# A change to a kernel

A Trainium2 kernel in raw Bass for eight cores. Each change is traced through the code before it is run; then its result is given, and at the end why.

## The inputs

From the reference program:

~~~python
kernel_name = 'mk_seq_preln_d1_jaxref_1024_e4e988'
~~~

The reference program's inputs, by name, type and shape, before any split over the cores:

~~~text
L0_attn_x: float32 [8, 2048, 1024]
L0_attn_Wq: float32 [1024, 1024]
L0_attn_bq: float32 [1024]
L0_attn_Wk: float32 [1024, 1024]
L0_attn_bk: float32 [1024]
L0_attn_Wv: float32 [1024, 1024]
L0_attn_bv: float32 [1024]
L0_attn_Wo: float32 [1024, 1024]
L0_attn_bo: float32 [1024]
L0_attn_g1: float32 [1024]
L0_attn_be1: float32 [1024]
L0_attn_W1: float32 [1024, 4096]
L0_attn_b1: float32 [4096]
L0_attn_W2: float32 [4096, 1024]
L0_attn_b2: float32 [1024]
L0_attn_g2: float32 [1024]
L0_attn_be2: float32 [1024]
L0_ffn_fast_b: float32 [16, 16]
L0_ffn_w_fc: float32 [4096, 1024]
L0_ffn_w_proj: float32 [1024, 4096]
L0_ffn_u: float32 [4096, 16]
L0_ffn_v: float32 [16, 1024]
L0_ffn_gate: float32 []
~~~

## The kernel

This version passes the check below. Parts that the changes do not touch are left out, as marked.

~~~python
import contextlib
import numpy as np
import concourse.bass as bass
import concourse.mybir as mybir
from concourse.bass_utils import run_bass_kernel_spmd
F32 = mybir.dt.float32
BF16 = mybir.dt.bfloat16
AF = mybir.ActivationFunctionType
ALU = mybir.AluOpType
AX = mybir.AxisListType
S, D, FF, NH, HD = 2048, 1024, 4096, 16, 64
ND, NF, NT = D // 128, FF // 128, S // 128
# ... lines 13 to 17 left out
NR = 4
# ... lines 19 to 29 left out
def slab_turn(n):
    return sum(1 for m in range(n + 1) if slab_buf(m) == slab_buf(n))
def out_index(n):
    return sum(1 for sl in SLABS[:n] if sl[0] != "wq")
STAGES = []
for _kind, _g in [("W1", 0), ("W2", 0), ("W1", 1), ("W2", 1), ("FC", 0), ("PJ", 0),
                  ("W1", 2), ("W2", 2), ("FC", 1), ("PJ", 1), ("W1", 3), ("W2", 3),
                  ("FC", 2), ("PJ", 2), ("FC", 3), ("PJ", 3)]:
    if _kind in ("W1", "FC"):
        STAGES.append((_kind, _g, 0, NF))
    else:
        for _h in range(2):
            STAGES.append((_kind, _g, _h, 16 if _kind == "W2" else 8))
RING0 = [sum(st[3] for st in STAGES[:k]) for k in range(len(STAGES) + 1)]
MAIN0 = [NF * sum(1 for st in STAGES[:k] if st[0] in ("W1", "FC")) for k in range(len(STAGES) + 1)]
HALF0 = [4 * sum(1 for st in STAGES[:k] if st[0] in ("W2", "PJ")) for k in range(len(STAGES) + 1)]
def stage_of(kind, g, h=0):
    return next(k for k, st in enumerate(STAGES) if st[:3] == (kind, g, h))
# ... lines 48 to 53 stand in the diff
    def __init__(self, eng, sem):
        self.eng, self.sem, self.n = eng, sem, 0
    def after(self, ins):
        ins.then_inc(self.sem, 1)
        self.n += 1
        self.eng.wait_ge(self.sem, self.n)
    def mark(self, ins):
        ins.then_inc(self.sem, 1)
# ... lines 62 to 65 left out
def build_program():
    nc = bass.Bass("TRN2", target_bir_lowering=False)
    def ext(name, shape):
        return nc.dram_tensor(name, shape, F32, kind="ExternalInput").ap()
    x_d = ext("x", [S, D])
    wq_d, wk_d, wv_d, wo_d = (ext(n, [D, D]) for n in ("wq", "wk", "wv", "wo"))
    w1t_d = ext("w1t", [NF, 128, ND, 128])
# ... lines 73 to 75 left out
    u_d = ext("u", [FF, 16])
    vw_d = ext("vw", [16, D])
    fbt_d = ext("fbt", [16, 16])
    gate_d = ext("gate", [1, 1])
    ident_d = ext("ident_in", [128, 128])
    b1_d = ext("b1c", [128, NF])
    bias_d = {nm: ext(nm, [D]) for nm in ("bq", "bk", "bv", "bo", "b2", "g1", "be1", "g2", "be2")}
    y_d = nc.dram_tensor("y", [S, D], F32, kind="ExternalOutput").ap()
# ... lines 84 to 90 stand in the diff
    def row(nm):
        return bias_d[nm].unsqueeze(0).partition_broadcast(128)
    with contextlib.ExitStack() as ctx:
        en = ctx.enter_context
        def sem(name):
            return en(nc.semaphore(name))
        T_t = en(nc.sbuf_tensor("T", [128, 16384], F32))
        H_t = en(nc.sbuf_tensor("H", [128, 16384], F32))
        R_t = en(nc.sbuf_tensor("R", [128, 19456], F32))
        ident = en(nc.sbuf_tensor("ident", [128, 128], F32))
        ident_b = en(nc.sbuf_tensor("ident_b", [128, 128], BF16))
        zeros_b = en(nc.sbuf_tensor("zeros_b", [128, 128], BF16))
        b1c = en(nc.sbuf_tensor("b1c_s", [128, NF], F32))
        vfb = en(nc.sbuf_tensor("vfb", [128, ND * 32], BF16))
# ... lines 105 to 125 left out
        def bankb(b):
            return psb[:, b * 1024:(b + 1) * 1024]
        def R(o, n=1024):
            return R_t[:, o:o + n]
# ... lines 130 to 135 left out
        PST = [R(8192), R(9216), R(10240), R(11264)]
        WST = [R(8192), R(9216)]
        WOUT = [Rb(10240), Rb(11264)]
        XS, Kb, Vb, Eb, BK, BV = R(12288), R(14336), R(15360), R(16384), R(17408), R(18432)
        ZHL = Rb(13312)
        QHL = [Rb(13312), Rb(18432)]
        Qb, BQ, KVT = R(12288), R(17408), R(14336)
        PJST = [R(15360, 512), R(15872, 512)]
        Wo = H_t[:, 0:8192]
        M_h, M_l = Hb[:, 16384:24576], Hb[:, 24576:32768]
        XO = [R(14336), R(12288)]
        PO = [R(16384), R(17408)]
        QN = R(9216)
        BO, G1, BE1 = (H_t[:, 4096 + 1024 * j:5120 + 1024 * j] for j in range(3))
# ... lines 150 to 156 stand in the diff
        PJ2 = [R(12288), R(18432)]
        PH0 = [R(8192 + 512 * t, 512) for t in range(4)]
        PH1 = [R(10240 + 512 * t, 512) for t in range(4)]
        ZH = [Rb(8192 + 512 * t, 512) for t in range(4)]
        ZL = [Rb(10240 + 512 * t, 512) for t in range(4)]
        X2 = [R(12288), R(18432)]
        ZT = R(13312)
        PIECE = [R(14336, 512), R(14848, 512), R(16384, 512)]
        TMP = [R(15360, 512), R(15872, 512)]
        RTMP = R(16896, 512)
# ... lines 167 to 186 left out
        q_hi, q_lo, bq_in, bq_ok = sem("q_hi"), sem("q_lo"), sem("bq_in"), sem("bq_ok")
# ... lines 188 to 190 left out
        o_mm, p_ev, a_var, a_rs, a_ok, a_hi, a_lo = (
            sem("o_mm"), sem("p_ev"), sem("a_var"), sem("a_rs"), sem("a_ok"), sem("a_hi"),
            sem("a_lo"))
        a_out = [sem("a_out0"), sem("a_out1")]
        ring_in = [sem(f"ring_in{j}") for j in range(NR)]
        pe_step, tmp_ok, hp, half_ev = sem("pe_step"), sem("tmp_ok"), sem("hp"), sem("half_ev")
        frow_in, u_in, scr_out, scr_in, spj_ok = (sem("frow_in"), sem("u_in"), sem("scr_out"),
                                                  sem("scr_in"), sem("spj_ok"))
        fs_in, fc_abs, fc_tern, fc_tr, fc_ot = ([sem("fs_in0"), sem("fs_in1")], sem("fc_abs"),
                                                sem("fc_tern"), sem("fc_tr"), sem("fc_ot"))
        fcs_out = [sem("fcs_out0"), sem("fcs_out1")]
        pj_in, pj_tern, pj_tr, pj_ot = ([sem("pj_in0"), sem("pj_in1")], sem("pj_tern"),
                                        sem("pj_tr"), sem("pj_ot"))
        pjs_out = [sem("pjs_out0"), sem("pjs_out1")]
        us_ok, u_tr, u_ev, ut_out = sem("us_ok"), sem("u_tr"), sem("u_ev"), sem("ut_out")
        pc_in = [sem(f"pc_in{j}") for j in range(3)]
        y_out = [sem(f"y_out{j}") for j in range(3)]
        l_x_in, x1_out = [sem("l_x_in0"), sem("l_x_in1")], [sem("x1_out0"), sem("x1_out1")]
        l_xb, l_v1, l_rs1, l_x1, l_v2, l_rs2, l_z, l_zh, l_zl = (
            sem("l_xb"), sem("l_v1"), sem("l_rs1"), sem("l_x1"), sem("l_v2"), sem("l_rs2"),
            sem("l_z"), sem("l_zh"), sem("l_zl"))
        t2_mm, t2_ok, y_tile = sem("t2_mm"), sem("t2_ok"), sem("y_tile")
        dve_own, act_own, pool_own = sem("dve_own"), sem("act_own"), sem("pool_own")
        def wait_tile(eng, j):
            eng.wait_ge(td[j % 2], sum(16 if m < NT else 32 for m in range(2 - j % 2, j + 1, 2)))
# ... lines 216 to 232 left out
        def prog_sync(sy):
            def load_x(s):
                sy.dma_start(out=XS, in_=x_d[s * 128:(s + 1) * 128, :]).then_inc(x_in, 16)
            def load_slab(n):
                kind, i, _ = SLABS[n]
                if kind == "w1":
                    src = w1t_d[i].rearrange("p k f -> p (k f)")
                elif kind == "wq":
                    src = wq_d[i * 128:(i + 1) * 128, :]
                else:
                    src = w2_d[i * 128:(i + 1) * 128, :]
# ... lines 244 to 317 left out
            for s in range(NT):
# ... lines 319 to 322 left out
                if s == 12:
                    sy.wait_ge(m_mm, 2 * ND)
                    for nm, dst in (("bo", BO), ("g1", G1), ("be1", BE1)):
                        sy.dma_start(out=dst, in_=row(nm)).then_inc(orow_in, 16)
# ... lines 327 to 333 left out
            def load_ring(n):
                kind, h, i = ring_src[n]
                b = n % NR
                if kind == "W1":
                    src, dst = w1s_d[i], RINGb[b]
                elif kind == "W2":
                    src, dst = w2s_d[h, i].rearrange("p a l c -> p (a l c)"), RINGb[b]
# ... lines 341 to 347 stand in the diff
            sy.dma_start(out=BE2, in_=row("be2")).then_inc(frow_in, 16)
            sy.dma_start(out=B2, in_=row("b2")).then_inc(frow_in, 16)
            for s in range(NT):
                slabs_of(2 * NT + s)
                if s + 2 < NT:
                    sy.wait_ge(p_ev, 2 * (s + 1))
# ... lines 354 to 363 left out
                if s == 12:
                    for b in range(2):
                        sy.wait_ge(wo_out[b], 16 * (NF // 2))
                    for n in range(NR):
                        load_ring(n)
            def load_fc(i):
                if i >= 2:
                    sy.wait_ge(fc_tern, i - 1)
                sy.dma_start(out=FST[i % 2], in_=wfc_d[i * 128:(i + 1) * 128, :]
                             ).then_inc(fs_in[i % 2], 16)
            def store_fc(i):
                sy.wait_ge(fc_ot, i + 1)
                sy.dma_start(out=fcs_d[i, :, 0:1024], in_=OUTT[i % 2]).then_inc(fcs_out[i % 2], 16)
            def load_pj(m):
                if m >= 2:
                    sy.wait_ge(pj_tern, m - 1)
                j, q = m // 4, m % 4
                sy.dma_start(out=PJ2[m % 2],
                             in_=wpj_d[j * 128:(j + 1) * 128, q * 1024:(q + 1) * 1024]
                             ).then_inc(pj_in[m % 2], 16)
# ... lines 384 to 397 stand in the diff
                    if n + NR < RING0[-1]:
                        nk = ring_src[n + NR][0]
                        if nk == "W2" and n + NR == RING0[1]:
                            wait_all_slabs(sy)
                        if nk == "FC" and n + NR == RING0[stage_of("FC", 0)]:
                            for b in range(2):
                                sy.wait_ge(fcs_out[b], 16 * NF // 2)
# ... lines 405 to 435 stand in the diff
                        wait_tile(sy, j - 2)
                        sy.wait_ge(l_zl, lt + 1)
                        for l, z in enumerate((ZH[lt % 4], ZL[lt % 4])):
# ... lines 439 to 446 stand in the diff
                            sy.dma_start(out=fcs_d[4 * qd:4 * qd + 4, :, 1024:1152]
                                         .transpose([1, 0, 2]),
                                         in_=UT.rearrange("p (i c) -> p i c", i=4)
                                         ).then_inc(ut_out, 16)
        def prog_pe(t):
            def transposes(j, src, b_hi=4, b_lo=5):
                hi, lo = src
                if j:
                    t.wait_ge(te_hi, j)
                for c in range(ND):
                    ins = t.transpose(bankb(b_hi)[:, c * 128:(c + 1) * 128],
                                      hi[:, c * 128:(c + 1) * 128], ident_b[:])
                ins.then_inc(tr_hi, 1)
                if j:
                    t.wait_ge(te_lo, j)
                for c in range(ND):
                    ins = t.transpose(bankb(b_lo)[:, c * 128:(c + 1) * 128],
                                      lo[:, c * 128:(c + 1) * 128], ident_b[:])
                ins.then_inc(tr_lo, 1)
            def both(buf):
                return buf[:, 0:1024], buf[:, 1024:2048]
            def project(s, b, j, wh, wl):
                ts = slice(s * 128, (s + 1) * 128)
                cols = slice(j * 512, (j + 1) * 512)
                for pi, (l, w) in enumerate(((0, wh), (1, wh), (0, wl))):
                    for k in range(ND):
                        ins = t.matmul(bank(b), T4[:, l, k, ts], wslab(w, k)[:, cols],
# ... lines 474 to 476 left out
            def kv_product(s):
                t.wait_ge(kq_n, s + 1)
                t.wait_ge(v_ev, 2 * (s + 1))
                for p in range(ND):
                    ins = t.matmul(bank(6 + p // 4)[:, (p % 4) * 128:(p % 4 + 1) * 128],
                                   Vb[:, p * 128:(p + 1) * 128], Kb[:, p * 128:(p + 1) * 128],
                                   start=False, stop=(s == NT - 1), skip_group_check=True)
                ins.then_inc(kv_mm, 1)
            def project_first(b, wh, wl, m0, done):
                for k in range(ND):
                    t.wait_ge(pw_split, m0 + k + 1)
                    for j in range(2):
                        cols = slice(j * 512, (j + 1) * 512)
                        for pi, (l, w) in enumerate(((0, wh), (1, wh), (0, wl))):
                            ins = t.matmul(bank(b + j), T4[:, l, k, 0:128], wslab(w, k)[:, cols],
                                           start=(pi == 0 and k == 0),
                                           stop=(pi == 2 and k == ND - 1))
                        if k == ND - 1:
                            ins.then_inc(done, 1)
# ... lines 496 to 499 left out
            for s in range(NT):
# ... lines 501 to 519 left out
                if s == 0:
                    t.wait_ge(par_in, 16 * 4)
                    for c in range(ND):
                        ins = t.matmul(bank(6)[:, c * 16:(c + 1) * 16],
                                       Eb[0:16, c * 128:(c + 1) * 128], fbt[:],
                                       start=True, stop=True)
                    ins.then_inc(vfb_mm, 1)
# ... lines 527 to 532 left out
            for s in range(NT):
# ... lines 534 to 541 left out
                if s >= 2:
                    t.wait_ge(q_hi, s - 1)
                    t.wait_ge(q_lo, s - 1)
# ... lines 545 to 557 left out
            for s in range(NT):
                t.wait_ge(te_hi, s + 2)
                t.wait_ge(te_lo, s + 2)
                for j in range(2):
                    if s < 2:
                        t.wait_ge(kq_ev, 2 * NT + 2 * (NT - 2 + s) + j + 1)
                    else:
                        t.wait_ge(p_ev, 2 * (s - 2) + j + 1)
                    project(s, 2 * (s % 2) + j, j, M_h, M_l).then_inc(o_mm, 1)
                if s < 2:
                    t.wait_ge(q_hi, NT - 2 + s + 1)
                    t.wait_ge(q_lo, NT - 2 + s + 1)
# ... lines 570 to 573 left out
            for k, (kind, g, h, ns) in enumerate(STAGES):
                base, other = 4 * (k % 2), 4 * ((k + 1) % 2)
                gcols = slice(g * GS, (g + 1) * GS)
                if k == len(STAGES) - 1:
                    ns -= NR
                for i in range(ns):
                    n = RING0[k] + i
                    slot = RINGb[n % NR]
                    if kind in ("W1", "FC"):
                        w = MAIN0[k] + i
                        b = base + i % 3
                        if i >= 3:
                            t.wait_ge(tmp_ok, w - 2)
                        elif k == 0:
                            t.wait_ge(p_ev, 2 * (NT - 2) + i + 1)
                        else:
# ... lines 590 to 597 stand in the diff
                                t.wait_ge(te_lo, NT + 1 + 4 * g + 4)
                            else:
                                wait_z1(t, g)
                        t.wait_ge(ring_in[n % NR], 16 * (n // NR + 1))
                        if kind == "W1":
                            for pi, (wl, l) in enumerate(((0, 0), (0, 1), (1, 0))):
                                for c in range(ND):
                                    o = wl * 1024 + c * 128
                                    ins = t.matmul(bank(b), slot[:, o:o + 128],
# ... lines 607 to 609 left out
                        else:
                            for l in range(2):
                                for c in range(ND):
                                    t.matmul(bank(b), slot[:, c * 128:(c + 1) * 128],
                                             T4[:, l, c, gcols], start=(l == 0 and c == 0),
                                             stop=False)
                            ins = t.matmul(bank(b), slot[0:96, 1024:1152], T2[0:96, :],
                                           start=False, stop=True)
                        ins.then_inc(pe_step, 1)
                    else:
                        t.wait_ge(ring_in[n % NR], 16 * (n // NR + 1))
                        per = 2 if kind == "W2" else 4
                        for e in range(per):
                            hi_i = i * per + e
                            if h == 0:
                                t.wait_ge(hp, MAIN0[k - 1] + hi_i + 1)
                            for tt in range(4):
                                if hi_i == 0:
                                    if h == 1:
# ... lines 629 to 643 stand in the diff
                                tk = slice(tt * 128, (tt + 1) * 128)
                                st_, sp_ = hi_i == 0, hi_i == NF - 1
                                hh, hl = h_pair(hi_i, 0)[:, tk], h_pair(hi_i, 1)[:, tk]
                                if kind == "W2":
                                    wh = slot[:, e * 1024:e * 1024 + 512]
                                    wl = slot[:, e * 1024 + 512:e * 1024 + 1024]
                                    t.matmul(bank(b), hh, wh, start=st_, stop=False)
# ... lines 651 to 657 stand in the diff
                    if k == 0 and i in (2, 4):
                        s = NT - 2 + i // 2 - 1
# ... lines 660 to 693 stand in the diff
                        if qd:
                            t.wait_ge(u_ev, qd)
                        else:
                            t.wait_ge(half_ev, HALF0[1] + 4)
                        for ii in range(4):
                            ins = t.transpose(bankb(7)[0:96, ii * 128:(ii + 1) * 128],
                                              UST[:, ii * 96:(ii + 1) * 96], ident_b[:])
                        ins.then_inc(u_tr, 1)
                    if k in T2_STAGE and i == t2_slot(kind):
                        zg = T2_STAGE[k]
                        t.wait_ge(half_ev, HALF0[k - 1] + 1)
                        wait_z1(t, zg)
                        zc = slice(zg * GS, (zg + 1) * GS)
                        for l in range(2):
                            for c in range(ND):
                                ins = t.matmul(bank(other)[0:32, :], vfb[:, c * 32:(c + 1) * 32],
                                               T4[:, l, c, zc], start=(l == 0 and c == 0),
                                               stop=(l == 1 and c == ND - 1))
                        ins.then_inc(t2_mm, 1)
            n0 = RING0[-1] - NR
            for n in range(n0, n0 + NR):
                t.wait_ge(ring_in[n % NR], 16 * (n // NR + 1))
            for tt in range(4):
# ... lines 717 to 723 stand in the diff
                                   stop=(hi_i == NF - 1))
                ins.then_inc(y_tile, 1)
        def prog_act(a):
            st = Steps(a, act_own)
            def t_lo(j, s, b=5):
                a.wait_ge(tr_lo, j + 1)
                a.copy(T4[:, 1, :, s * 128:(s + 1) * 128],
                       bankb(b).rearrange("p (c t) -> p c t", c=ND)).then_inc(te_lo, 1)
            def z_affine(s):
# ... lines 733 to 738 left out
                elif s:
                    wait_tile(a, s - 1)
                a.copy(ZHL[:, 0:1024], XS).then_inc(z_hi, 1)
            def p_hi(m):
                a.wait_ge(pw_in[m % 4], 16 * (m // 4 + 1))
                w = wv_h if m < ND else wk_h
                a.copy(wslab(w, m % ND), PST[m % 4]).then_inc(pw_hi, 1)
            def slab_hi(n):
                kind, i, _ = SLABS[n]
                a.wait_ge(ws_in[slab_buf(n)], 16 * slab_turn(n))
                if kind == "wq":
                    dst = wslab(wq_h, i)
                else:
# ... lines 752 to 755 left out
                    dst = WOUT[o % 2][:, 0:1024]
                a.copy(dst, WST[slab_buf(n)]).then_inc(ws_hi, 1)
# ... lines 758 to 773 left out
            a.copy(ident_b[:], ident[:]).then_inc(idb_ok, 1)
# ... lines 775 to 804 left out
            for s in range(NT):
# ... lines 806 to 830 left out
                a.copy(QHL[s % 2][:, 0:1024], QN).then_inc(q_hi, 1)
                pj_abs(4 * s + 2)
                pj_abs(4 * s + 3)
            for s in range(NT):
                slabs_of(2 * NT + s)
                t_lo(NT + 1 + s - 2, (s - 2) % NT)
                a.wait_ge(a_ok, s + 1)
                a.wait_ge(tr_lo, NT + s)
                a.copy(QHL[s % 2][:, 0:1024], PO[s % 2]).then_inc(a_hi, 1)
            def fc_scale(i):
                a.wait_ge(fs_in[i % 2], 16 * (i // 2 + 1))
                if i == 0:
                    a.wait_ge(a_out[0], 16 * (NT // 2))
                else:
                    a.wait_ge(fc_tern, i)
                for c in range(2):
                    if c:
                        a.wait_ge(fc_abs, 2 * i + 1)
                    a.activation(RTMP, FST[i % 2][:, c * 512:(c + 1) * 512], AF.Abs,
                                 accum_out=fsum[:, c:c + 1]).then_inc(fc_abs, 1)
            def fc_out(i):
                a.wait_ge(fc_tr, i + 1)
                if i >= 2:
# ... lines 854 to 872 stand in the diff
                        src = bank(base + i % 3)
                        a.wait_ge(pe_step, RING0[k] + i + 1)
                        if kind == "W1":
                            if w >= 2:
                                a.wait_ge(hp, w - 1)
                            a.activation(TMP[w % 2], src, AF.Gelu, bias=b1c[:, i:i + 1]
                                         ).then_inc(tmp_ok, 1)
                        else:
                            a.wait_ge(tmp_ok, w)
# ... lines 882 to 902 stand in the diff
                        if qd:
                            a.wait_ge(ut_out, 16 * qd)
                        a.copy(UT[0:96, :], bankb(7)[0:96, 0:512]).then_inc(u_ev, 1)
                    if k in LN_STAGE and i % 8 == 5:
                        lt = 4 * LN_STAGE[k] + i // 8
                        a.wait_ge(l_z, lt + 1)
                        a.copy(ZH[i // 8], ZT).then_inc(l_zh, 1)
        def prog_dve(v):
            st = Steps(v, dve_own)
            def t_hi(j, s, b=4):
                v.wait_ge(tr_hi, j + 1)
                v.tensor_copy(T4[:, 0, :, s * 128:(s + 1) * 128],
                              bankb(b).rearrange("p (c t) -> p c t", c=ND)).then_inc(te_hi, 1)
# ... lines 916 to 926 left out
            def p_lo(m):
                v.wait_ge(pw_hi, m + 1)
                wh, wl = (wv_h, wv_l) if m < ND else (wk_h, wk_l)
# ... lines 930 to 1011 left out
            for s in range(NT):
# ... lines 1013 to 1023 left out
                if s == 2:
                    v.wait_ge(kvt_ok, 1)
                    for p in range(ND):
                        src = bank(6 + p // 4)[:, (p % 4) * 128:(p % 4 + 1) * 128]
# ... lines 1028 to 1045 left out
                if s:
                    v.wait_ge(q_lo, s)
# ... lines 1048 to 1061 left out
            for s in range(NT):
# ... lines 1063 to 1067 left out
                for j in range(2):
                    cols = slice(j * 512, (j + 1) * 512)
                    v.wait_ge(o_mm, 2 * s + j + 1)
                    v.scalar_tensor_tensor(P[:, cols], bank(2 * (s % 2) + j), nmr0[:, s:s + 1],
                                           XO[s % 2][:, cols], ALU.add, ALU.add
                                           ).then_inc(p_ev, 1)
                    v.wait_ge(p_ev, 2 * s + j + 1)
# ... lines 1075 to 1095 left out
            def ternary(w, sc, dst, done):
                st.after(v.tensor_scalar(nthr, sc, -0.5, None, ALU.mult))
                st.after(v.tensor_scalar(GT, w, 2.0, sc, ALU.mult, ALU.is_gt))
                v.scalar_tensor_tensor(dst, w, nthr, GT, ALU.is_lt, ALU.subtract).then_inc(done, 1)
            def fc_ternary(i):
                v.wait_ge(fc_abs, 2 * (i + 1))
                sc = sc_fc[:, i:i + 1]
                st.after(v.tensor_tensor(fadd, fsum[:, 0:1], fsum[:, 1:2], ALU.add))
                st.after(v.tensor_scalar(sc, fadd, INV_D, 1e-5, ALU.mult, ALU.max))
                if i >= 2:
                    v.wait_ge(fc_tr, i - 1)
                elif i == 0:
                    wait_all_slabs(v)
                    v.wait_ge(a_out[1], 16 * (NT // 2))
                ternary(FST[i % 2], sc, TERN[i % 2], fc_tern)
            def pj_ternary(m):
                v.wait_ge(pj_in[m % 2], 16 * (m // 2 + 1))
                if m:
# ... lines 1114 to 1121 stand in the diff
                q = HALF0[k] + t
                dst = (PH0 if h == 0 else PH1)[t]
                v.wait_ge(pe_step, RING0[k] + ns)
                v.wait_ge(pc_in[q % 3], 16 * (q // 3 + 1))
                if g:
                    wait_tile(v, NT + 4 * (g - 1) + t)
                v.tensor_tensor(dst, bank(4 * (k % 2) + t), PIECE[q % 3], ALU.add
                                ).then_inc(half_ev, 1)
                v.wait_ge(half_ev, q + 1)
                st.after(v.tensor_tensor(dst, dst, B2[:, h * 512:(h + 1) * 512], ALU.add))
                return v.bn_stats(bnh[:, 6 * t:6 * t + 6] if h == 0 else bn6[:, 6:12], dst)
            def pj_half(k, t):
                kind, g, h, ns = STAGES[k]
                q = HALF0[k] + t
                if k == len(STAGES) - 1:
                    v.wait_ge(y_tile, t + 1)
                else:
                    v.wait_ge(pe_step, RING0[k] + ns)
# ... lines 1140 to 1143 left out
                v.tensor_tensor(PIECE[q % 3], tmp, PIECE[q % 3], ALU.add).then_inc(half_ev, 1)
            def ln_step(k, i):
                g, t, part = LN_STAGE[k], i // 8, i % 8
                lt = 4 * g + t
# ... lines 1148 to 1159 left out
                elif part == 2:
                    v.wait_ge(l_rs1, lt + 1)
                    v.wait_ge(l_xb, lt + 1)
# ... lines 1163 to 1166 left out
                    v.wait_ge(l_x1, 2 * lt + 2)
# ... lines 1168 to 1171 left out
                elif part == 4:
                    v.wait_ge(l_rs2, lt + 1)
                    if lt:
                        v.wait_ge(l_zh, lt)
                    v.tensor_scalar(ZT, X, mv2[:, 0:1], rs, ALU.subtract, ALU.mult
                                    ).then_inc(l_z, 1)
                elif part == 6:
                    v.wait_ge(l_zh, lt + 1)
                    v.wait_ge(l_z, lt + 1)
                    v.tensor_tensor(ZL[t], ZT, ZH[t], ALU.subtract).then_inc(l_zl, 1)
            def u_stack(qd):
                UF3 = UF.rearrange("p (i r) -> p i r", r=16)
                if qd == 0:
                    v.wait_ge(u_in, 16)
# ... lines 1186 to 1188 left out
                    st.after(v.tensor_tensor(UF3, UF3,
                                             gs_fc.unsqueeze(2).broadcast_to([128, NF, 16]),
                                             ALU.mult))
                else:
                    v.wait_ge(u_tr, qd)
# ... lines 1194 to 1201 left out
            for k, (kind, g, h, ns) in enumerate(STAGES):
                other = 4 * ((k + 1) % 2)
                if kind in ("W2", "PJ") and h == 1:
                    for tt in range(4):
                        if kind == "W2":
                            st.after(w2_half(k - 1, tt))
                        else:
                            if tt == 0 and k == stage_of("PJ", 0, 1):
# ... lines 1210 to 1228 stand in the diff
                        if k == 3 and i % 4 == 1:
                            u_stack(i // 4)
                    if k in T2_STAGE and i == t2_slot(kind):
                        v.wait_ge(t2_mm, T2_STAGE[k] + 1)
                        st.after(v.tensor_copy(T2[0:32, :], bank(other)[0:32, :]))
# ... lines 1234 to 1236 left out
                    if kind in ("W1", "FC"):
                        w = MAIN0[k] + i
                        v.wait_ge(tmp_ok, w + 1)
# ... lines 1240 to 1242 left out
            for tt in range(4):
                pj_half(len(STAGES) - 1, tt)
        def prog_pool(gp):
            st = Steps(gp, pool_own)
            gp.wait_ge(consts, 1)
            def rstd_z(s):
                gp.wait_ge(z_var, s + 1)
                st.after(gp.tensor_tensor(rstd0[:, s:s + 1], veps, half_pow[:, 0:1], ALU.pow))
# ... lines 1251 to 1256 left out
            for s in range(NT):
                gp.wait_ge(a_var, s + 1)
                gp.tensor_tensor(rs, veps, half_pow[:, 0:1], ALU.pow).then_inc(a_rs, 1)
                gp.wait_ge(a_ok, s + 1)
                gp.dma_start(out=a_d[s * 128:(s + 1) * 128, :], in_=PO[s % 2]
                             ).then_inc(a_out[s % 2], 16)
            def load_piece(q):
                kind, g, h, t = PIECES[q]
                if q >= 3:
                    if PIECES[q - 3][0] == "W2":
                        gp.wait_ge(half_ev, q - 2)
                    else:
                        gp.wait_ge(y_out[q % 3], 16 * y_stores_before(q, q % 3))
                lt = 4 * g + t
                rows = slice(lt * 128, (lt + 1) * 128)
                if kind == "W2":
                    src = a_d
                else:
                    src = x1_d
                    gp.wait_ge(x1_out[lt % 2], 16 * (lt // 2 + 1))
                gp.dma_start(out=PIECE[q % 3], in_=src[rows, h * 512:(h + 1) * 512]
                             ).then_inc(pc_in[q % 3], 16)
            def store_y(q):
                kind, g, h, t = PIECES[q]
                lt = 4 * g + t
                gp.wait_ge(half_ev, q + 1)
                gp.dma_start(out=y_d[lt * 128:(lt + 1) * 128, h * 512:(h + 1) * 512],
                             in_=PIECE[q % 3]).then_inc(y_out[q % 3], 16)
            def load_x2(lt):
                if lt >= 2:
                    gp.wait_ge(x1_out[lt % 2], 16 * (lt // 2))
                    gp.wait_ge(l_z, lt - 1)
                gp.dma_start(out=X2[lt % 2], in_=x_d[lt * 128:(lt + 1) * 128, :]
                             ).then_inc(l_x_in[lt % 2], 16)
            def ln_tile(lt):
                gp.wait_ge(l_x_in[lt % 2], 16 * (lt // 2 + 1))
                gp.tensor_tensor(X2[lt % 2], X2[lt % 2], BE2, ALU.add).then_inc(l_xb, 1)
                gp.wait_ge(l_v1, lt + 1)
                gp.tensor_tensor(rs, veps, half_pow[:, 0:1], ALU.pow).then_inc(l_rs1, 1)
                gp.wait_ge(l_x1, 2 * lt + 2)
                gp.dma_start(out=x1_d[lt * 128:(lt + 1) * 128, :], in_=X2[lt % 2]
                             ).then_inc(x1_out[lt % 2], 16)
                gp.wait_ge(l_v2, lt + 1)
                gp.tensor_tensor(rs, veps, half_pow[:, 0:1], ALU.pow).then_inc(l_rs2, 1)
            for b in range(2):
                gp.wait_ge(a_out[b], 16 * (NT // 2))
            gp.wait_ge(frow_in, 48)
            for q in range(3):
                load_piece(q)
            NP = len(PIECES)
            for k, (kind, g, h, ns) in enumerate(STAGES):
                if kind == "W2" and h == 1:
                    for t in range(4):
# ... lines 1310 to 1322 stand in the diff
                        ln_tile(lt)
                if kind == "PJ" and h == 1:
                    for t in range(4):
                        q = HALF0[k - 1] + t
                        store_y(q)
                        if t:
                            load_piece(q + 2)
                if k in YEV_STAGE:
                    for t in range(4):
                        q = HALF0[k - 1] + t
# ... lines 1333 to 1335 left out
                    q = HALF0[k - 1] + 3
                    if q + 3 < NP:
                        load_piece(q + 3)
            for t in range(4):
                q = HALF0[len(STAGES) - 1] + t
# ... lines 1341 to 1343 left out
            for b in range(3):
                gp.wait_ge(y_out[b], 16 * y_stores_before(NP, b))
# ... lines 1346 to 1379 left out
~~~

## The check

Each version is built for the chip and then run in the instruction-level simulator with its race detector on. The run must end, and the outputs must be finite and agree with the reference within bounds. A version can fail by a data race, a semaphore race, a deadlock, NaN or inf, wrong values, a read of memory that it has not written, or a refusal by the build. The simulator fills memory that was never written with NaN and refuses most reads of bytes that still belong to an earlier tile.

## Change 1, to the kernel above

~~~diff
--- before.py
+++ after.py
@@ -48,6 +48,18 @@
 LN_STAGE = {stage_of("W2", g, 1) + 1: g for g in range(G)}
 T2_STAGE = {k + 2: g for k, g in LN_STAGE.items()}
 YEV_STAGE = {stage_of("PJ", g, 1) + 1: g for g in range(G)}
+FC_STEPS = ([(0, i) for i in range(6, 32, 2)] + [(1, i) for i in (0, 1, 2, 3, 4, 5, 6, 8, 10, 12, 14)]
+            + [(2, i) for i in range(0, 16, 2)])
+FC_BEFORE = [sum(1 for st in FC_STEPS if st[0] < k) for k in range(4)]
+def fc_slab(k, i):
+    return FC_STEPS.index((k, i)) if (k, i) in FC_STEPS else None
+PJ_STAGE = stage_of("W2", 1, 0)
+def pj_slab(k, i):
+    return 16 * (k - PJ_STAGE) + i if k in (PJ_STAGE, PJ_STAGE + 1) else None
+def fc_bank(m):
+    return (6, 2, 4)[FC_STEPS[m][0]] + m % 2
+def pj_bank(m):
+    return (6 if m < 16 else 2) + m % 2
 def t2_slot(kind):
     return 6 if kind == "W2" else 3
 class Steps:
@@ -84,7 +96,7 @@
     w1s_d = nc.dram_tensor("w1s", [NF, 128, 2048], BF16).ap()
     w2s_d = nc.dram_tensor("w2s", [2, NF // 2, 128, 2, 2, 512], BF16).ap()
     fcs_d = nc.dram_tensor("fcs", [NF, 128, 1152], BF16).ap()
-    pjs_d = nc.dram_tensor("pjs", [2, NF // 4, 128, 4, 512], BF16).ap()
+    pjs_d = nc.dram_tensor("pjs", [2, NF // 4, 128, 4, 4, 128], BF16).ap()
     a_d = nc.dram_tensor("a_res", [S, D], F32).ap()
     x1_d = nc.dram_tensor("x1_res", [S, D], F32).ap()
     scr_d = nc.dram_tensor("sc_row", [D], F32).ap()
@@ -150,7 +162,7 @@
         RINGb = [Rb(1024 * j) for j in range(NR)]
         G2, BE2, B2, SCROW = R(4096), R(5120), R(6144), R(7168)
         UF, UT, UST = R(16896, 512), Rb(17920, 256), Rb(17664, 192)
-        FST = [R(8192), R(9216)]
+        FST = [R(12288), R(18432)]
         TERN = [Rb(10240, 512), Rb(10752, 512)]
         OUTT = [Rb(11264, 512), Rb(11776, 512)]
         GT = Rb(17664, 512)
@@ -341,7 +353,7 @@
                 elif kind == "FC":
                     src, dst = fcs_d[i], RINGb[b][:, 0:1152]
                 else:
-                    src, dst = pjs_d[h, i].rearrange("p a c -> p (a c)"), RINGb[b]
+                    src, dst = pjs_d[h, i].rearrange("p j a c -> p (j a c)"), RINGb[b]
                 sy.dma_start(out=dst, in_=src).then_inc(ring_in[b], 16)
             sy.wait_ge(kq_mm, 4 * NT)
             sy.dma_start(out=G2, in_=row("g2")).then_inc(frow_in, 16)
@@ -384,14 +396,11 @@
             def store_pj(m):
                 sy.wait_ge(pj_ot, m + 1)
                 j, q = m // 4, m % 4
-                for e in range(2):
-                    sy.dma_start(out=pjs_d[j // 4, 2 * q + e, :, :,
-                                           (j % 4) * 128:(j % 4 + 1) * 128],
-                                 in_=OUTT[m % 2][:, e * 512:(e + 1) * 512]
-                                 .rearrange("p (a c) -> p a c", a=4)).then_inc(pjs_out[m % 2], 16)
+                sy.dma_start(out=pjs_d[j // 4, 2 * q:2 * q + 2, :, j % 4].transpose([1, 0, 2, 3]),
+                             in_=OUTT[m % 2].rearrange("p (e a c) -> p e a c", e=2, a=4)
+                             ).then_inc(pjs_out[m % 2], 16)
+            sy.wait_ge(p_ev, 2 * NT)
             load_fc(0)
-            sy.wait_ge(q_lo, NT)
-            load_fc(1)
             for k, (kind, g, h, ns) in enumerate(STAGES):
                 for i in range(ns):
                     n = RING0[k] + i
@@ -405,31 +414,38 @@
                             sy.wait_ge(ut_out, 16 * 8)
                         if nk == "PJ" and n + NR == RING0[stage_of("PJ", 0)]:
                             for b in range(2):
-                                sy.wait_ge(pjs_out[b], 32 * 16)
+                                sy.wait_ge(pjs_out[b], 16 * 16)
                         sy.wait_ge(pe_step, n + 1)
                         load_ring(n + NR)
-                    if k == 0:
-                        if i + 2 < NF:
-                            load_fc(i + 2)
-                        if i == 10:
-                            sy.wait_ge(p_ev, 2 * NT)
+                    m = fc_slab(k, i)
+                    if m is not None:
+                        if m == 0:
                             sy.wait_ge(tr_lo, 2 * NT + 1)
+                            load_fc(1)
+                        elif m + 1 < NF:
+                            load_fc(m + 1)
+                        if m:
+                            store_fc(m - 1)
+                    if k == 2 and i == 15:
+                        store_fc(NF - 1)
+                        sy.wait_ge(fc_abs, 2 * NF)
+                        sy.dma_start(out=UF.rearrange("p (i r) -> p i r", r=16),
+                                     in_=u_d.rearrange("(i p) r -> i p r", p=128)
+                                     .transpose([1, 0, 2])).then_inc(u_in, 16)
+                    m = pj_slab(k, i)
+                    if m is not None:
+                        if m == 0:
+                            sy.wait_ge(l_z, 4)
+                            for b in range(2):
+                                sy.wait_ge(x1_out[b], 16 * 2)
                             load_pj(0)
                             load_pj(1)
-                        if i:
-                            store_fc(i - 1)
-                    if k in (1, 2):
-                        m = i if k == 1 else 16 + i
-                        if m == 0:
-                            store_fc(NF - 1)
-                            sy.wait_ge(fc_abs, 2 * NF)
-                            sy.dma_start(out=UF.rearrange("p (i r) -> p i r", r=16),
-                                         in_=u_d.rearrange("(i p) r -> i p r", p=128)
-                                         .transpose([1, 0, 2])).then_inc(u_in, 16)
                         if m + 2 < 32:
                             load_pj(m + 2)
                         if m:
                             store_pj(m - 1)
+                    if k == PJ_STAGE + 2 and i == 0:
+                        store_pj(31)
                     if k in LN_STAGE and i % 8 == 7:
                         lt = 4 * LN_STAGE[k] + i // 8
                         j = NT + lt
@@ -439,8 +455,6 @@
                             sy.dma_start(out=T4[:, l, :, lt * 128:(lt + 1) * 128], in_=z,
                                          transpose=True).then_inc(td[j % 2], 16)
                     if k == 3:
-                        if i == 0:
-                            store_pj(31)
                         if i % 4 == 3:
                             qd = i // 4
                             sy.wait_ge(u_ev, qd + 1)
@@ -590,8 +604,10 @@
                             t.wait_ge(half_ev, HALF0[k - 2] + i + 1)
                             if k - 1 in T2_STAGE:
                                 t.wait_ge(t2_ok, T2_STAGE[k - 1] + 1)
-                            if k == 3 and i < 2:
-                                t.wait_ge(pj_ot, 31 + (1 if i else 0))
+                            if k == 3:
+                                t.wait_ge(fc_ot, NF)
+                            if k == PJ_STAGE + 2:
+                                t.wait_ge(pj_ot, 32)
                         if i == 0:
                             if kind == "W1":
                                 t.wait_ge(te_hi, NT + 1 + 4 * g + 4)
@@ -629,15 +645,15 @@
                                         if tt == 0:
                                             t.wait_ge(tmp_ok, MAIN0[k])
                                         if tt == 2 and k == 2:
+                                            t.wait_ge(fc_ot, FC_BEFORE[2])
+                                        if tt == 2 and k == PJ_STAGE + 1:
                                             t.wait_ge(pj_ot, 16)
-                                        if tt == 3 and k == 5:
-                                            t.wait_ge(u_ev, 8)
                                     elif k == 1:
                                         if tt == 0:
                                             t.wait_ge(te_hi, 2 * NT + 1)
                                             t.wait_ge(te_lo, 2 * NT + 1)
                                         if tt == 2:
-                                            t.wait_ge(fc_ot, NF)
+                                            t.wait_ge(fc_ot, FC_BEFORE[1])
                                     elif k >= 3:
                                         t.wait_ge(half_ev, HALF0[k - 2] + tt + 1)
                                 b = base + tt
@@ -651,7 +667,7 @@
                                     t.matmul(bank(b), hl, wh, start=False, stop=False)
                                     ins = t.matmul(bank(b), hh, wl, start=False, stop=sp_)
                                 else:
-                                    wh = slot[:, e * 512:(e + 1) * 512]
+                                    wh = slot.rearrange("p (j a c) -> p a j c", j=4, a=4)[:, e]
                                     t.matmul(bank(b), hh, wh, start=st_, stop=False)
                                     ins = t.matmul(bank(b), hl, wh, start=False, stop=sp_)
                         ins.then_inc(pe_step, 1)
@@ -660,34 +676,36 @@
                         t.wait_ge(a_hi, s + 1)
                         t.wait_ge(a_lo, s + 1)
                         transposes(NT + 1 + s, both(QHL[s % 2]))
-                    if k == 0:
-                        for m in ([i - 1] if i < NF - 1 else [i - 1, i]):
-                            if m >= 0:
-                                t.wait_ge(fc_tern, m + 1)
-                                if m >= 2:
-                                    t.wait_ge(fc_ot, m - 1)
-                                for c in range(ND):
-                                    ins = t.transpose(bankb(6 + m % 2)[:, c * 128:(c + 1) * 128],
-                                                      TERN[m % 2][:, c * 128:(c + 1) * 128],
-                                                      ident_b[:])
-                                ins.then_inc(fc_tr, 1)
-                    if k in (1, 2):
-                        m0 = i if k == 1 else 16 + i
-                        for m in ([m0 - 1] if i < 15 else [m0 - 1, m0]):
-                            if m >= 0 and not (k == 2 and i == 0):
-                                b = (2 if k == 1 else 4) + m % 2
-                                t.wait_ge(pj_tern, m + 1)
-                                if m >= 2:
-                                    t.wait_ge(pj_ot, m - 1)
-                                if m in (0, 1):
-                                    t.wait_ge(tmp_ok, MAIN0[1])
-                                if m in (16, 17):
-                                    t.wait_ge(half_ev, m % 2 + 1)
-                                for c in range(ND):
-                                    ins = t.transpose(bankb(b)[:, c * 128:(c + 1) * 128],
-                                                      TERN[m % 2][:, c * 128:(c + 1) * 128],
-                                                      ident_b[:])
-                                ins.then_inc(pj_tr, 1)
+                    m = fc_slab(k, i - 1) if i else None
+                    if m is not None:
+                        t.wait_ge(fc_tern, m + 1)
+                        if m >= 2:
+                            t.wait_ge(fc_ot, m - 1)
+                        if m == FC_BEFORE[1]:
+                            t.wait_ge(tmp_ok, MAIN0[1])
+                        if m == FC_BEFORE[2]:
+                            t.wait_ge(half_ev, 2)
+                        for c in range(ND):
+                            ins = t.transpose(bankb(fc_bank(m))[:, c * 128:(c + 1) * 128],
+                                              TERN[m % 2][:, c * 128:(c + 1) * 128],
+                                              ident_b[:])
+                        ins.then_inc(fc_tr, 1)
+                    m0 = pj_slab(k, i)
+                    if m0 is not None:
+                        for m in [m0 - 1] * (i > 0) + [m0] * (i == 15):
+                            t.wait_ge(pj_tern, m + 1)
+                            if m >= 2:
+                                t.wait_ge(pj_ot, m - 1)
+                            if m == 0:
+                                t.wait_ge(tmp_ok, MAIN0[PJ_STAGE])
+                                t.wait_ge(u_ev, 8)
+                            if m == 16:
+                                t.wait_ge(half_ev, HALF0[PJ_STAGE] + 4)
+                            for c in range(ND):
+                                ins = t.transpose(bankb(pj_bank(m))[:, c * 128:(c + 1) * 128],
+                                                  TERN[m % 2][:, c * 128:(c + 1) * 128],
+                                                  ident_b[:])
+                            ins.then_inc(pj_tr, 1)
                     if k == 3 and i % 4 == 2:
                         qd = i // 4
                         t.wait_ge(us_ok, qd + 1)
@@ -717,7 +735,8 @@
                 tk = slice(tt * 128, (tt + 1) * 128)
                 for i in range(4 * NR):
                     hi_i = NF - 4 * NR + i
-                    wh = RINGb[(n0 + i // 4) % NR][:, (i % 4) * 512:(i % 4 + 1) * 512]
+                    wh = RINGb[(n0 + i // 4) % NR].rearrange("p (j a c) -> p a j c", j=4,
+                                                             a=4)[:, i % 4]
                     b = 4 * ((len(STAGES) - 1) % 2) + tt
                     t.matmul(bank(b), h_pair(hi_i, 0)[:, tk], wh, start=False, stop=False)
                     ins = t.matmul(bank(b), h_pair(hi_i, 1)[:, tk], wh, start=False,
@@ -854,19 +873,17 @@
                     a.wait_ge(fcs_out[i % 2], 16 * (i // 2))
                 else:
                     wait_all_slabs(a)
-                a.copy(OUTT[i % 2], bankb(6 + i % 2)).then_inc(fc_ot, 1)
+                a.copy(OUTT[i % 2], bankb(fc_bank(i))).then_inc(fc_ot, 1)
             def pj_out(m):
                 a.wait_ge(pj_tr, m + 1)
                 if m >= 2:
-                    a.wait_ge(pjs_out[m % 2], 32 * (m // 2))
+                    a.wait_ge(pjs_out[m % 2], 16 * (m // 2))
                 else:
                     a.wait_ge(fcs_out[m % 2], 16 * NF // 2)
-                a.copy(OUTT[m % 2], bankb((2 if m < 16 else 4) + m % 2)).then_inc(pj_ot, 1)
+                a.copy(OUTT[m % 2], bankb(pj_bank(m))).then_inc(pj_ot, 1)
             a.preload_act_table_set("gelu_and_others")
             for k, (kind, g, h, ns) in enumerate(STAGES):
                 base, other = 4 * (k % 2), 4 * ((k + 1) % 2)
-                if k == 0:
-                    fc_scale(0)
                 for i in range(ns):
                     if kind in ("W1", "FC"):
                         w = MAIN0[k] + i
@@ -882,21 +899,17 @@
                             st.after(a.activation(RTMP, src, AF.Relu, scale=scn_fc[:, i:i + 1]))
                             a.wait_ge(hp, w - 1)
                             a.activation(TMP[w % 2], RTMP, AF.Square).then_inc(tmp_ok, 1)
-                    if k == 0:
-                        if i + 1 < NF:
-                            fc_scale(i + 1)
-                        if i:
-                            fc_out(i - 1)
-                        if i in (2, 4):
-                            s = NT - 2 + i // 2 - 1
-                            t_lo(NT + 1 + s, s)
-                        if i == NF - 1:
-                            fc_out(i)
-                    if k in (1, 2):
-                        m0 = i if k == 1 else 16 + i
-                        for m in ([m0 - 1] if i < 15 else [m0 - 1, m0]):
-                            if m >= 0 and not (k == 2 and i == 0):
-                                pj_out(m)
+                    if k == 0 and i in (2, 4):
+                        s = NT - 2 + i // 2 - 1
+                        t_lo(NT + 1 + s, s)
+                    if fc_slab(k, i) is not None:
+                        fc_scale(fc_slab(k, i))
+                    if i and fc_slab(k, i - 1) is not None:
+                        fc_out(fc_slab(k, i - 1))
+                    m0 = pj_slab(k, i)
+                    if m0 is not None:
+                        for m in [m0 - 1] * (i > 0) + [m0] * (i == 15):
+                            pj_out(m)
                     if k == 3 and i % 4 == 2:
                         qd = i // 4
                         a.wait_ge(u_tr, qd + 1)
@@ -1114,8 +1127,11 @@
                     v.wait_ge(pj_tern, m)
                 if m >= 2:
                     v.wait_ge(pj_tr, m - 1)
-                else:
-                    v.wait_ge(fc_tr, NF)
+                elif m == 0:
+                    wait_tile(v, NT + 2)
+                    wait_tile(v, NT + 3)
+                    v.wait_ge(u_tr, 8)
+                    v.wait_ge(ut_out, 16 * 8)
                 ternary(PJ2[m % 2], sc_pj[:, m // 4:m // 4 + 1], TERN[m % 2], pj_tern)
             def w2_half(k, t):
                 kind, g, h, ns = STAGES[k]
@@ -1210,19 +1226,22 @@
                                 v.wait_ge(scr_in, 16)
                             pj_half(k - 1, tt)
                 for i in range(ns):
-                    if k == 0:
-                        fc_ternary(i)
-                        if i in (2, 4):
-                            s = NT - 2 + i // 2 - 1
-                            t_hi(NT + 1 + s, s)
-                    if k in (1, 2):
-                        pj_ternary(i if k == 1 else 16 + i)
+                    if k == 0 and i in (2, 4):
+                        s = NT - 2 + i // 2 - 1
+                        t_hi(NT + 1 + s, s)
+                    if fc_slab(k, i) is not None:
+                        fc_ternary(fc_slab(k, i))
+                    if pj_slab(k, i) is not None:
+                        pj_ternary(pj_slab(k, i))
                     if k in YEV_STAGE and i in (0, 2, 4, 6):
                         pj_half(k - 1, i // 2)
                     if k in LN_STAGE:
                         if k == 3 and i == 0:
                             for b in range(2):
-                                v.wait_ge(pjs_out[b], 32 * 16)
+                                v.wait_ge(fcs_out[b], 16 * NF // 2)
+                        if k == PJ_STAGE + 2 and i == 0:
+                            for b in range(2):
+                                v.wait_ge(pjs_out[b], 16 * 16)
                         ln_step(k, i)
                         if k == 3 and i == 0:
                             v.memset(UT[96:128, :], 0.0)
@@ -1310,13 +1329,16 @@
                         q = HALF0[k - 1] + t
                         load_piece(q + 3)
                 if k == 3:
-                    gp.wait_ge(pj_tern, 32)
+                    gp.wait_ge(fc_tern, NF)
                     load_x2(0)
                     load_x2(1)
+                if k == PJ_STAGE + 2:
+                    gp.wait_ge(pj_tern, 32)
+                    load_x2(4)
                 if k in LN_STAGE:
                     for t in range(4):
                         lt = 4 * LN_STAGE[k] + t
-                        if lt >= 1 and lt + 1 < NT and lt + 1 >= 2:
+                        if lt >= 1 and lt + 1 < NT and lt + 1 != 4:
                             load_x2(lt + 1)
                         q = HALF0[k - 1] + t
                         load_piece(q + 3)
~~~

### Trace

1. Hunks in order.
   - FC_STEPS, FC_BEFORE, fc_slab, pj_slab, fc_bank and pj_bank are new helpers.
   - `pjs_d` becomes [2, 8, 128, 4, 4, 128].
   - FST moves to R(12288), R(18432), shared with PJ2 and X2.
   - The PJ ring source view is renamed.
   - Sync: one DMA per `store_pj`, counts of 16, `load_fc(0)` after `p_ev`, new slots for FC and PJ slabs, and UF loaded at k=2.
   - PE: new bank waits, a strided `wh`, moved transposes (banks 6/7, 2/3, 4/5; then 6/7, 2/3).
   - ACT and DVE: moved slab work, with LN waits at k=3 and k=6.
   - Pool: `load_x2(4)` moves to k=6.

2. Numbers. Stages are 0 W1, 1-2 W2, 3 W1, 4-5 W2, 6 FC, 7-8 PJ. So PJ_STAGE=4, LN_STAGE has 3, 6, 12, 18, and T2_STAGE starts at 5. FC_STEPS has 13+11+8=32 entries and FC_BEFORE=[0,13,24,32]. HALF0[1..6]=0,4,8,8,12,16. Every step (k,i) has an i+1 in its stage: the last are (0,30), (1,14), (2,14), transposed at i=31, 15, 15. All 32 slabs are covered.

3. FST at R(12288) overlaps XO[1]. Could `load_fc(0)` overwrite a live residual? `sy.wait_ge(p_ev, 2 * NT)` precedes it, and p_ev counts the adds that read XO. FST[1] covers QHL[1]. Its last reader is transpose j=NT+1+15, which brings tr_lo to 2*NT+1, the value awaited before `load_fc(1)`.

4. Does that early `p_ev` wait block the ring? Ring entries 0 to 3 are loaded at s=12. The last p_ev needs o_mm of s=15, which PE issues before stage 0. The tr_lo wait comes at (0,6), after PE's transposes at i=2 and 4, whose ring entry 4 is loaded at sync step 0. No cycle shows there.

5. FC pipeline, first trip: at (0,6) ACT scales slab 0 after `a_out[0]`, since RTMP lies in PO[0]. DVE waits all slabs and `a_out[1]` before GT and TERN. PE transposes into bank 6 at i=7 and ACT copies it out there. Sync at (0,8) calls `load_fc(2)` (fc_tern 1) and `store_fc(0)` (fc_ot 1). Middle trip m=14 at (1,1): the load was issued at (1,0) after fc_tern 13; DVE needs fc_tr 13, which came at (0,31). PE at i=1 transposes 13, needing fc_tern 14 and fc_ot 12. Last, m=31 at (2,14): sync stores 30, then at (2,15) stores 31. Each wait names earlier work, so the chain advances.

6. FC banks. Stage 0 matmuls use 0 to 2, slabs 6 and 7. Stage 1 uses 4 to 7 and waits fc_ot 13 at tt=2, before banks 6 and 7. Slabs 13 to 23 use banks 2 and 3 after tmp_ok 32. Stage 2 waits fc_ot 24 at tt=2. Slabs 24 to 31 use 4 and 5 after half_ev 2, which are the drains of those two banks. Stage 3 waits `fc_ot, NF` before banks 4 to 6. No bank is open to two engines.

7. Does PH0 or PH1 hit slab buffers? `w2_half(1,t)` in stage 2 writes PH0 at 8192 to 10240, which FST no longer holds. PH1 covers 10240 to 12288, TERN and OUTT; DVE waits `fcs_out` 16*16 on both parities at k=3, i=0. That count is 16 stores per parity, all complete.

8. X2 and FST share bytes: Pool's `gp.wait_ge(fc_tern, NF)` precedes `load_x2(0)` and `load_x2(1)`. UF shares RTMP and is loaded after fc_abs 64; DVE waits u_in in `u_stack` at k=3, i=1, later than (2,15). The memset of UT follows GT's last use on the same DVE queue after the fcs_out wait.

9. PJ buffers at k=4. PJ2 overlays X2: sync waits l_z 4 and x1_out 32 on each parity, meaning all reads for lt 0 to 3 are over. Pool's new condition loads 2 and 3 in stage 3 and skips 4, so nobody loads X2 in between. TERN covers ZL of group 0; `wait_tile` for NT+2 and NT+3 covers both parities of the transposing DMAs. OUTT follows through pj_tern and pj_tr. GT over UST and UT waits u_tr 8 and ut_out 128.

10. PJ trips. m=0: loads 0 and 1, then 2 after pj_tern 1. m=1: store 0 after pj_ot 1, from PE's transpose at i=1. ACT's m=2 waits pjs_out[0]=16, that store. At i=15 PE does 14 and 15. At (5,0) DVE first runs `w2_half(4,*)`, then ternary 16, which needs pj_tr 15. Sync's load 18 waits pj_tern 17; store 15 follows. Store 31 is at (6,0). Could (6,0) jam, DVE waiting there for pjs_out 256? PE's step 0 needs half_ev 9, t2_ok 1 and pj_ot 32, all produced in stage 5, so sync passes pe_step and stores. It closes.

11. PJ banks. Slabs 0 to 15 use 6 and 7 after tmp_ok 64 and u_ev 8, which also replaces the removed u_ev wait of k=5. Stage 5 waits pj_ot 16 at tt=2. Slabs 16 to 31 use 2 and 3 after half_ev 12; the T2 product uses bank 0. Stage 6 waits pj_ot 32 before its banks, and stage 8's bank 3 follows later on PE.

12. Pool at k=6 waits pj_tern 32, then loads 4; lt=4 loads 5 under the same wait. The stage 5 ternaries do not need it. PH1 of group 1 sits behind pjs_out 256.

13. New layout. The store view is [2,128,4,128] transposed to [128,2,4,128], equal to OUTT's (e a c) = 2*4*128 = 1024. Block e*4+a of quarter q is FF tile 8q+4e+a, in ring entry 2q+e. The reader `"p (j a c) -> p a j c"`, `[:, e]`, yields [128,4,128] with step 512 in j: columns j*128+c, 512 in all, hi_i = 4i+e. The tail uses the same view. The values match. The partition stays in dim 0, the form the Trainium skill requires of SBUF operands. Is the shape against a 2-D bank refused? The Trainium skill limits the output to 512 columns, which holds. Whether the builder compares ranks cannot be read here.

14. Left-out lines hide `wait_z1`, parts of `ln_step` and where the FC scale columns are derived; the printed `u_stack` runs at k=3, after slab 31. Nothing printed contradicts the new order. The riskiest access is the load of PJ2 over X2 at (4,0), closed by `sy.wait_ge(l_z, 4)` with the x1_out waits. The forecast is a pass, with leftover risk in the rank of the strided matmul operand.

Verdict before the run: it passes the check (chance of passing: 81 in 100).

### Result

The version passed the check.

## Why change 1 passed

A near version deadlocked:

~~~text
DeadlockException: Deadlock detected!
simulate(): machine quiescent with 5 timeline(s) still parked — deadlock:
  Core 0: SP waits for PE, PE waits for DVE, DVE waits for ACT, ACT waits for SP.
  Core 0: SP is stuck at I-576 (EventSemaphore, just before kernel.py:355): pe_step (Sem171) is 4 and must be >= 5. PE I-6056 (Matmult, kernel.py:622) would add 1, but comes 34 instructions after I-6022, where PE is stuck; 439 more instructions would add to it.
[cut]
~~~

From that version to this one (the hunks that bear on the fault; 4 others are left out):

~~~diff
--- before.py
+++ after.py
@@ -49,12 +49,14 @@
 T2_STAGE = {k + 2: g for k, g in LN_STAGE.items()}
 YEV_STAGE = {stage_of("PJ", g, 1) + 1: g for g in range(G)}
+FC_STEPS = ([(0, i) for i in range(6, 32, 2)] + [(1, i) for i in (0, 1, 2, 3, 4, 5, 6, 8, 10, 12, 14)]
+            + [(2, i) for i in range(0, 16, 2)])
+FC_BEFORE = [sum(1 for st in FC_STEPS if st[0] < k) for k in range(4)]
 def fc_slab(k, i):
-    n = RING0[k] + i
-    return n // 2 if k <= 2 and n % 2 == 0 else None
+    return FC_STEPS.index((k, i)) if (k, i) in FC_STEPS else None
 PJ_STAGE = stage_of("W2", 1, 0)
 def pj_slab(k, i):
     return 16 * (k - PJ_STAGE) + i if k in (PJ_STAGE, PJ_STAGE + 1) else None
 def fc_bank(m):
-    return (6, 2, 4)[0 if m < 16 else 1 if m < 24 else 2] + m % 2
+    return (6, 2, 4)[FC_STEPS[m][0]] + m % 2
 def pj_bank(m):
     return (6 if m < 16 else 2) + m % 2
@@ -418,10 +420,8 @@
                     m = fc_slab(k, i)
                     if m is not None:
-                        if m == 2:
+                        if m == 0:
                             sy.wait_ge(tr_lo, 2 * NT + 1)
                             load_fc(1)
-                            load_fc(2)
-                            load_fc(3)
-                        elif 2 < m and m + 1 < NF:
+                        elif m + 1 < NF:
                             load_fc(m + 1)
                         if m:
~~~

The place most likely to break was where `load_fc(1)` falls. FST[1], at R(18432), lies over QHL[1], so that load waits `sy.wait_ge(tr_lo, 2 * NT + 1)`. PE reaches that count only at the transposes of step (0,4).

The near version gave slab 1 to step (0,2), but loaded it in sync step 4, after `sy.wait_ge(pe_step, n + 1)` had asked for 5. ACT's `fc_scale(1)` at (0,2) therefore waits `fs_in[1]`, DVE waits `fc_abs`, and PE at the end of step 3 waits `fc_tern` 2. The message shows this ring of four with pe_step at 4. PE's wait is not named, but the count fits: after `fc_tern` at I-6022 come 8 transposes, the `tmp_ok` and `ring_in` waits and 24 matmuls, ending at I-6056, 34 later.

The passing version starts at `range(6, 32, 2)`. Sync at (0,6) passes `pe_step` 7, then tr_lo 33, and loads slab 1, which ACT first needs at (0,8). PE meets `fc_tern` 1 at step 7, fed by the early `load_fc(0)`. The rule comes from the code: a load may not wait for a PE step that PE issues after its own wait for that load's slab; here pe_step 5 belongs to step 4, behind the `fc_tern` 2 wait of step 3.

On a chip. No chip run of this version is shown, and a pass in the simulator leaves that open.

The trace in hindsight. The forecast was right. Step 4 decided it, placing the tr_lo wait at (0,6), after PE's transposes at 2 and 4; step 5 followed slab 0 but not slab 1's load to its use at (0,8). The pass settles the builder's view of the strided `wh`, left open in step 13. Step 14 named `wait_z1`, parts of `ln_step` and the FC scale columns as left out; the simulator run met no fault in them. Step 14 ranked the load of PJ2 over X2 as riskiest; the near run broke at the FC start instead.

To carry over. When slab work is rescheduled across queues, check for the first few slabs that each load is issued before any wait on a PE step that comes after PE's own wait for that slab, counting the waits guarding the reused buffer.
